# Patch pooling, token attention and mixture-of-experts feed-forward over images

A Trainium2 kernel in raw Bass, and a series of changes to it. Each change is traced through the code, then its result is given.

The images are taken in eight groups of sixteen, and the sync queue loads each group as 21 tiles of 128 partitions into the two slots of `xt`. VectorE, ScalarE and GpSimd each sum a share of the 14 patches of a tile, GpSimd into `row_sum`, from which VectorE finishes the sums in `pooled`, ordered by `x_in` and the summed and read semaphores. A preparation phase builds the masks, the transposed and split weights and the Gram matrix products in `blockG`. After it, the feed-forward of one group runs in 63 steps of chunk and expert, while the items of `PLAN` carry the next group through tokens, normalisation, attention and gates. Matrix rounds of these items alternate between the two `aux` banks, filled under `aux_full` and emptied under `aux_dve` or `aux_act`.

## The inputs

The reference program's inputs, by name, type and shape:

~~~text
x: float32 [128, 12, 224, 224]
L0_tok_channel_weights: float32 [12, 192]
L0_attn_proj_w: float32 [192, 192]
L0_attn_proj_b: float32 [192]
L0_ffn_gate_weight: float32 [8, 192]
L0_ffn_gate_bias: float32 [8]
L0_ffn_w1: float32 [8, 128, 192]
L0_ffn_w2: float32 [8, 192, 128]
L0_ffn_w3: float32 [8, 128, 192]
L0_ffn_sw1: float32 [128, 192]
L0_ffn_sw2: float32 [192, 128]
L0_ffn_sw3: float32 [128, 192]
~~~

## The kernel

This version passes the check below. Parts that the changes do not touch are left out, as marked.

~~~python
import concourse.bass as bass
from concourse import mybir
from concourse.alu_op_type import AluOpType as ALU
from contextlib import ExitStack
F32 = mybir.dt.float32
BF16 = mybir.dt.bfloat16
F32R = mybir.dt.float32r
ACT = mybir.ActivationFunctionType
AX = mybir.AxisListType
NB, CH, IMG, PATCH = 128, 12, 224, 16
NP = IMG // PATCH
TOK, NQ, D = NP * NP, 64, 192
NK = TOK - NQ
NE, INTER = 8, 128
EX = NE + 1
EPS = 1e-5
GB = 16
NG = NB // GB
CG = 3
HALF = NP // 2
HT = HALF * NP
UNITS = 2 * GB
UC, XC = CH + 2, CH
SPL = 3
ROW = IMG * PATCH
TILES = CG * HALF
SLOTS = 2
CHUNKS = [(True, 0, 512), (True, 512, 512), (False, 0, 512), (False, 2048, 64)]
CHUNKS += [(False, 512 * i, 512) for i in (1, 2, 3)]
TT = [(n + 127) // 128 for _, _, n in CHUNKS]
QCH = 2
EVAC = [sum((t + 1) // 2 for t in TT[QCH:c + 1]) for c in range(len(TT))]
KPAD = 2176
NCH = len(CHUNKS)
STEPS = NCH * EX
GT = 8 + 17
CWCOL = 1024 + GB * NK
SHARE = {"dve": (0, 7), "act": (7, 9), "pool": (9, NP)}
SHARE_K = {"dve": (0, 1), "act": (1, 8), "pool": (8, NP)}
SHARE0 = {"dve": (0, 8), "act": (8, 12), "pool": (12, NP)}
POOL_MAX = 6
ROWS = 3
PLAN = {
# ... lines 44 to 46 left out
    6: [("stats2", 0)],
    7: [("PHT", 0), ("VHw", 0), ("Uw", 0)],
    8: [("PHT", 1), ("VHT", 0), ("Uw", 1)],
    9: [("S", 0), ("S", 1), ("Uw", 2)],
    11: [("S", 2), ("VHw", 1)],
# ... lines 52 to 73 left out
    36: [("XT", 0), ("XT", 1)],
    37: [("x2", 3), ("X", 6)],
    38: [("x2", 4), ("X", 7)],
    39: [("XT", 2)],
    40: [("XT", 3)],
    41: [("GQ", 0)],
    42: [("GQ", 1), ("keyG", 0)],
    43: [("keyG", 1), ("G", 0)],
    59: [("C", 0), ("C", 1)],
    60: [("C", 2), ("C", 6)],
    61: [("C", 3), ("C", 4), ("C", 5)],
}
A_FIRST = 2
GATES = 40
for _s in range(14):
    PLAN[45 + _s] = [("gate", n) for n in range(3 * _s, min(GATES, 3 * _s + 3))] + PLAN.get(45 + _s, [])
ITEMS = [it for s in sorted(PLAN) for it in PLAN[s]]
PE_KINDS = ("tok", "V", "PHT", "VHT", "S", "U", "ET", "AH", "M", "X", "H", "XT", "GQ", "G", "C")
DVE_KINDS = ("tok", "H", "AH", "XT")
ROUNDS = [it for it in ITEMS if it[0] in PE_KINDS]
NR = len(ROUNDS)
R = {it: i for i, it in enumerate(ROUNDS)}
BYDVE = [sum(1 for it in ROUNDS[:i + 1] if it[0] in DVE_KINDS) for i in range(NR)]
BYACT = [i + 1 - BYDVE[i] for i in range(NR)]
S_IMGS = [(0, 3), (3, 3), (6, 2), (8, 3), (11, 3), (14, 2)]
LINKS = 61
LATE = {s: i for i, s in enumerate([4, 6, 8, 10, 12, 13, 16, 19, 22, 25, 29, 36, 38, 41, 46, 49, 52, 55, 58])}
EARLY = {0: 19, 1: 20}
LATE0 = {s: i for i, s in enumerate([4, 6, 8, 10, 12, 14, 16, 18, 20, 22, 25, 28, 31, 34, 38, 44, 47, 50, 53])}
def items_at(step):
    return PLAN.get(step, [])
def share(g, t):
    if g.k is None and (g.off == 0 or g.off == 1 and t < len(LATE)):
        return SHARE0
    among_keys = any(LATE[s] == t for s in LATE if s >= QCH * EX)
    return SHARE_K if among_keys else SHARE
def tiles_at(g, step, groups_left=2):
    found = []
    if groups_left >= 1 and step in EARLY:
        found.append((g.plus(1), EARLY[step]))
    late = LATE0 if g.off < 0 else LATE
    if groups_left >= 2 and step in late:
        found.append((g.plus(2), late[step]))
    return found
class G:
    def __init__(self, k, off):
        self.k, self.off = k, off
    def plus(self, n):
        return G(self.k, self.off + n)
    @property
    def par(self):
        return self.off % 2
    def num(self):
        return self.off if self.k is None else self.k * 2 + self.off
    def at(self, per_group, n):
        v = self.off * per_group + n
        return v if self.k is None else self.k * (2 * per_group) + v
    def slot(self, t):
        return (self.off * TILES + t) % SLOTS
    def landed(self, t):
        v = 16 * ((self.off * TILES + t) // SLOTS + 1)
        return v if self.k is None else self.k * (16 * 2 * TILES // SLOTS) + v
    def bank(self, r):
        return (self.off * NR + r) % 2
    def stored(self, c):
        def upto(g, c):
            n = 0
            for gg in range(g + 1):
                for cc in range(NCH if gg < g else c + 1):
                    if (gg + cc) % 2 == (g + c) % 2:
                        n += TT[cc]
            return n
        n = upto(self.off, c) * 16
        return n if self.k is None else self.k * (sum(TT) * 16) + n
    def before(self, c):
        return self.stored(c) - 16 * TT[c]
def wait(eng, sem, value):
    if not isinstance(value, int) or value > 0:
        eng.wait_ge(sem, value)
def build(nc, x, cw, proj_w, proj_b, gate_w, gate_b, w1, w2, w3, sw1, sw2, sw3, out):
    ctx = ExitStack()
    with ctx:
        def sb(name, shape, dt=F32):
            return ctx.enter_context(nc.sbuf_tensor(name, shape, dt))
        def sem(name):
            return ctx.enter_context(nc.semaphore(name))
# ... lines 160 to 187 left out
        HR = 3
# ... lines 189 to 191 left out
        V = sb("V", [HT, UNITS, CH + 1])
        val = sb("val", [HT, UNITS, CH + 1])
        res = sb("res", [HT, UNITS, CH + 1])
        stat = sb("stat", [HT, 8, UNITS])
        SPT = sb("SPT", [HT, UNITS, SPL, SPL, UC], BF16)
        PH = sb("PH", [HT, UNITS, 32])
        PHT = sb("PHT", [128, 2, 4, HT])
        VHT = sb("VHT", [128, 8, NQ])
        attw = sb("attw", [128, 8 * 128 + 8 * TOK + 16 * NQ])
        sums = sb("sums", [NQ, 4, GB])
        Asb = sb("Asb", [NQ, 2, 8 * CH])
        Msb = sb("Msb", [128, 2, 3 * D])
# ... lines 204 to 207 left out
        CS = sb("CS", [128, GT, SPL, NE], BF16)
# ... lines 209 to 212 left out
        E = attw[0:NQ, 1024:1024 + 8 * TOK].rearrange("p (b n) -> p b n", b=8)
        ET = attw[0:HT, 1024 + 8 * TOK:].rearrange("p (u q) -> p u q", u=16)
# ... lines 215 to 220 left out
        w2_natA = attw[:, 0:EX * INTER].rearrange("p (e i) -> p e i", e=EX)
        w2_natB = attw[0:64, EX * INTER:2 * EX * INTER].rearrange("p (e i) -> p e i", e=EX)
        WSP = tokT[0:CH, :, :].rearrange("p a b -> p (a b)")[:, 0:SPL * (2 * EX * INTER + NE)].rearrange(
            "p (s n) -> p s n", s=SPL)
        CSP = SPT[0:UC, :, :, :, :].rearrange("p a b c d -> p (a b c d)")[:, 0:SPL * D].rearrange("p (s n) -> p s n", s=SPL)
        pw_natA = h2q[:, 0, :]
        pw_natB = h2q[0:64, 1, :]
        g_nat = h2q[0:NE, 2, :]
        CWn = h2q[0:CH, 3, :]
        cres = h2q[0:UC, 4, :]
        CWcT = [rq[:, 0:3, :].rearrange("p a b -> p (a b)")[:, 0:CH], gs[:, 3, 0:CH]]
        G13 = sums[0:CH, :, :].rearrange("p a b -> p (a b)")[:, 0:CH + 1]
        rep = val[0:CH, :, :].rearrange("p a b -> p (a b)")[:, 0:CG * 128]
        repG = gs[:, :, :].rearrange("p a b -> p (a b)")[:, 0:CG * (CH + 1)].rearrange("p (k c) -> p k c", k=CG)
        bmask = PHT[:, 0, 0:CG, 0:UNITS]
        rmask = gt[0:8 * CH, 0, 0:8]
        wres = attw[0:CH, 2 * EX * INTER:2 * EX * INTER + 1024]
        bank = [ctx.enter_context(nc.psum_tensor(f"bank{i}", [128, 512], F32)) for i in range(8)]
        cw_ps, out_ps, aux = bank[3], bank[4:6], bank[6:8]
        def h_ps(step, k):
            return bank[(2 * step + k) % 3]
        assert 2 * STEPS % 3 == 0
        x_in = [sem(f"x_in{i}") for i in range(SLOTS)]
        dve_summed, act_summed, pool_summed = sem("dve_summed"), sem("act_summed"), sem("pool_summed")
        pool_read, tree_step, rows_used = sem("pool_read"), sem("tree_step"), sem("rows_used")
        h1_ready, h3_ready, cw_ready = sem("h1_ready"), sem("h3_ready"), sem("cw_ready")
        silu_done, gated_done, h_done = sem("silu_done"), sem("gated_done"), sem("h_done")
        l2_step, evac_dve, evac_act = sem("l2_step"), sem("evac_dve"), sem("evac_act")
        out_stored = [sem(f"out_stored{i}") for i in range(2)]
        aux_full, aux_dve, aux_act = sem("aux_full"), sem("aux_dve"), sem("aux_act")
        high_ready = sem("high_ready")
        dve_link, prep_link = sem("dve_link"), sem("prep_link")
        var_ready, rstd_ready = sem("var_ready"), sem("rstd_ready")
        ph_ready, vh_ready = sem("ph_ready"), sem("vh_ready")
        u_rep, x_rep = sem("u_rep"), sem("x_rep")
        max_ready, x2_ready, cs_ready = sem("max_ready"), sem("x2_ready"), sem("cs_ready")
        w_in, cw_in, pb_in, cwr_in, gb_in = sem("w_in"), sem("cw_in"), sem("pb_in"), sem("cwr_in"), sem("gb_in")
        const_done, prep_full, prep_dve, prep_act = sem("const_done"), sem("prep_full"), sem("prep_dve"), sem("prep_act")
        cwc_ready, cwx_split, w_split, wx_in, cwx_in = sem("cwc_ready"), sem("cwx_split"), sem("w_split"), sem("wx_in"), sem("cwx_in")
        ready = sem("ready")
        pool_link = sem("pool_link")
        pe_passed, dve_passed = sem("pe_passed"), sem("dve_passed")
        xv = x.rearrange("(g b) c (s i h) w -> g i (b c s) (h w)", b=GB, s=2, h=PATCH)
        def x_rows(num, t):
            k, i = t // HALF, t % HALF
            return xv[num, i, 128 * k:128 * k + 128, :]
        PREP = [("CWcT", 0), ("CWcT", 1), ("G", 0), ("gate", 0), ("repG", 0), ("gate", 1)]
        PREP += [("W0", i) for i in range(5)] + [("W1", i) for i in range(5)]
        PREP += [("Wc", i) for i in range(5)] + [("w2", i) for i in range(5)] + [("proj", 0), ("proj", 1)]
        WCOLS = 2 * EX * INTER
        def tiles_after(r):
            return [t for t in range(TILES) if min(len(PREP) - 1, 3 + t * 4 // 3) == r]
        P_AT = {it: i for i, it in enumerate(PREP)}
        P_DVE = [kind in ("W0", "W1", "gate") or i % 2 == 0 for i, (kind, _) in enumerate(PREP)]
        P_DVE_N = [sum(P_DVE[:i + 1]) for i in range(len(PREP))]
        P_ACT_N = [i + 1 - P_DVE_N[i] for i in range(len(PREP))]
        def w4(i):
            return 4 * i, min(4, 2 * EX - 4 * i)
        def wc(i):
            return 512 * i, min(512, WCOLS + NE - 512 * i)
        def prep_copies(r):
# ... lines 282 to 285 left out
            if kind == "G":
                return [(G13[:, 0:CH], ps[0:CH, 0:CH])]
            if kind == "repG":
                return [(repG, ps[:, 0:CG * (CH + 1)].rearrange("p (k c) -> p k c", k=CG))]
            if kind == "w2":
                k = min(2, EX - 2 * i)
# ... lines 292 to 296 left out
        def split_dst(r):
            kind, i = PREP[r]
            if kind == "gate":
                return NE, (gT0h if i == 0 else gT1s)[:, :], gT0l[:, :] if i == 0 else None
            a, k = w4(i)
            a, n = a * 128, k * 128
            return n, (WT0h if kind == "W0" else WT1s)[:, a:a + n], WT0l[:, a:a + n] if kind == "W0" else None
        block = ctx.enter_context(nc.Block())
        @block.sync
        def _(sp):
            sp.dma_start(CWn, cw).then_inc(cw_in, 16)
            sp.wait_ge(const_done, 1)
            sp.dma_start(CW14[CH + 1:UC, :], proj_b.rearrange("(a d) -> a d", a=1)).then_inc(pb_in, 16)
            for k, (w, shared) in enumerate(((w1, sw1), (w3, sw3))):
                sp.dma_start(w13_nat[:, k * EX:k * EX + NE, :], w.rearrange("e i d -> i e d")).then_inc(w_in, 16)
                sp.dma_start(w13_nat[:, k * EX + NE, :], shared).then_inc(w_in, 16)
            for nat, a, b in ((w2_natA, 0, 128), (w2_natB, 128, D)):
                sp.dma_start(nat[:, 0:NE, :], w2[:, a:b, :].rearrange("e d i -> d e i")).then_inc(w_in, 16)
                sp.dma_start(nat[:, NE, :], sw2[a:b, :]).then_inc(w_in, 16)
            sp.dma_start(pw_natA, proj_w[0:128, :]).then_inc(w_in, 16)
            sp.dma_start(pw_natB, proj_w[128:D, :]).then_inc(w_in, 16)
            sp.dma_start(g_nat, gate_w).then_inc(w_in, 16)
            sp.dma_start(gbias[:, :], gate_b.partition_broadcast(128)).then_inc(gb_in, 16)
            for t in range(SLOTS):
                sp.dma_start(xt[:, t, :], x_rows(0, t)).then_inc(x_in[t], 16)
            sp.wait_ge(cwc_ready, 1)
            for b in range(8):
                sp.dma_start(CWr_src[b * CH:(b + 1) * CH, :], CW14[0:CH, :]).then_inc(cwr_in, 16)
            sp.wait_ge(cwx_split, 1)
            for s in range(SPL):
                for q in range(SPL):
                    a = (s * SPL + q) * UC
                    sp.dma_start(CWx[a:a + UC, :], CSP[:, s, :]).then_inc(cwx_in, 16)
            def load(g, t):
                for s in (dve_summed, act_summed, pool_read):
                    wait(sp, s, g.at(TILES, t - SLOTS + 1))
                slot = g.slot(t)
                sp.dma_start(xt[:, slot, :], x_rows(g.num(), t)).then_inc(x_in[slot], 16)
            def store(g, c):
                query, col, n = CHUNKS[c]
                st = stage[:, (g.par + c) % 2, :, :]
                done = out_stored[(g.par + c) % 2]
                if query:
                    sp.wait_ge(evac_dve, g.at(4, 2 * c + 2))
                else:
                    sp.wait_ge(evac_act, g.at(EVAC[-1], EVAC[c]))
                og = out.rearrange("(g b) t d -> g b t d", b=GB)[g.num()]
                for t in range((n + 127) // 128):
                    if query:
                        b0 = (col + 128 * t) // NQ
                        dst = og[b0:b0 + 2, 0:NQ, :]
                    elif n == 512:
                        dst = og[4 * t:4 * t + 4, NQ + col // GB:NQ + col // GB + 32, :]
                    else:
                        dst = og[:, TOK - 4:TOK, :]
                    sp.dma_start(dst, st[0:min(n, 128), t, :]).then_inc(done, 16)
            def load_after(g, t):
                if t + SLOTS < TILES:
                    load(g, t + SLOTS)
                elif g.k is not None or g.off < NG - 1:
                    load(g.plus(1), t + SLOTS - TILES)
            def ffn_dma(g, left):
                for step in range(STEPS):
                    c, e = divmod(step, EX)
                    for gt_, t in tiles_at(g, step, left):
                        load_after(gt_, t)
                    if e == 3 and c > 0:
                        store(g, c - 1)
                store(g, NCH - 1)
# ... lines 366 to 370 left out
            ffn_dma(G(None, 0), 2)
            with sp.Fori(0, 2) as k:
                for off in (1, 2):
                    ffn_dma(G(k, off), 2)
# ... lines 375 to 377 left out
            for s in range(2):
                sp.wait_ge(out_stored[s], sum(TT) * 16 * NG // 2)
        @block.gpsimd
        def _(pool):
            links = [0]
            def link(ins):
                links[0] += 1
                ins.then_inc(pool_link, 1)
                pool.wait_ge(pool_link, links[0])
            nc.gpsimd.memset(CW14[:, :], 1.0).then_inc(const_done, 1)
            link(nc.gpsimd.memset(ident[:, :], 0.0))
            link(nc.gpsimd.affine_select(out=ident[:, :], in_=ident[:, :], compare_op=ALU.not_equal, fill=1.0,
                                         base=0, pattern=[[-1, 128]], channel_multiplier=1))
            nc.gpsimd.tensor_copy(identb[:, :], ident[:, :]).then_inc(const_done, 1)
            nc.gpsimd.memset(mhalf[:, :], -0.5)
            link(nc.gpsimd.memset(rep, 0.0))
            link(nc.gpsimd.affine_select(out=rep.rearrange("p (b c s) -> p b c s", b=GB, c=CH),
                                         in_=rep.rearrange("p (b c s) -> p b c s", b=GB, c=CH),
                                         compare_op=ALU.not_equal, fill=1.0, base=0,
                                         pattern=[[0, GB], [-1, CH], [0, 2]], channel_multiplier=1))
            link(nc.gpsimd.memset(bmask, 0.0))
            for c in range(CH):
                link(nc.gpsimd.affine_select(out=bmask.rearrange("p k (s b) -> p k s b", s=2),
                                             in_=bmask.rearrange("p k (s b) -> p k s b", s=2),
                                             compare_op=ALU.not_equal, fill=1.0, base=-2 * c,
                                             pattern=[[128, CG], [-1, 2], [-2 * CH, GB]], channel_multiplier=1))
            link(nc.gpsimd.memset(rmask, 1.0))
            link(nc.gpsimd.affine_select(out=rmask, in_=rmask, compare_op=ALU.is_ge, fill=0.0, base=0,
                                         pattern=[[-CH, 8]], channel_multiplier=1))
            link(nc.gpsimd.affine_select(out=rmask, in_=rmask, compare_op=ALU.is_ge, fill=0.0, base=CH - 1,
                                         pattern=[[CH, 8]], channel_multiplier=-1))
            link(nc.gpsimd.memset(sel[:, :, :], 0.0))
            for s in range(SPL):
                link(nc.gpsimd.affine_select(out=sel[:, :, :], in_=sel[:, :, :], compare_op=ALU.not_equal, fill=1.0,
                                             base=-NE * s, pattern=[[-1, NE], [0, 128]], channel_multiplier=1))
            for i in range(NE):
                nc.gpsimd.memset(order8[:, i:i + 1], float(NE - i))
            nc.gpsimd.memset(Wx[:, :], 0.0)
            link(nc.gpsimd.memset(keymask[:, :], 1.0))
            link(nc.gpsimd.memset(keymask[0:NQ, 0:GB], 0.0))
            nc.gpsimd.memset(PH[:, :, :], 0.0).then_inc(const_done, 1)
            def pool_tile(g, t, a, b):
                n = (b - a) * PATCH
                src = xt[:, g.slot(t), :].rearrange("p (h w) -> p h w", h=PATCH)[:, :, a * PATCH:b * PATCH]
                kh = kh_sum[:, :, 0:n]
                def add(step, out, in0, in1):
                    nc.gpsimd.tensor_tensor(out=out, in0=in0, in1=in1, op=ALU.add).then_inc(tree_step, 1)
                    pool.wait_ge(tree_step, g.at(2 * TILES, 2 * t + step))
                pool.wait_ge(x_in[g.slot(t)], g.landed(t))
                wait(pool, pool_summed, g.at(TILES, t))
                nc.gpsimd.tensor_tensor(out=kh, in0=src[:, 0:8, :], in1=src[:, 8:16, :],
                                        op=ALU.add).then_inc(pool_read, 1)
                pool.wait_ge(pool_read, g.at(TILES, t + 1))
                add(1, kh[:, 0:4, :], kh[:, 0:4, :], kh[:, 4:8, :])
                add(2, kh[:, 0:2, :], kh[:, 0:2, :], kh[:, 2:4, :])
                wait(pool, rows_used, g.at(TILES, t - ROWS + 1))
                nc.gpsimd.tensor_tensor(out=row_sum[:, t % ROWS, 0:n], in0=kh[:, 0, :], in1=kh[:, 1, :],
                                        op=ALU.add).then_inc(pool_summed, 1)
            def item(g, kind, i):
                if kind == "stats":
                    pool.wait_ge(var_ready, g.at(3, 1))
                    nc.gpsimd.tensor_tensor(out=stat[:, 1, :], in0=stat[:, 0, :], in1=mhalf[0:HT, :],
                                            op=ALU.pow).then_inc(rstd_ready, 1)
                elif kind == "stats2":
                    pool.wait_ge(var_ready, g.at(3, 2))
                    nc.gpsimd.tensor_tensor(out=stat[:, 4, :], in0=stat[:, 3, :], in1=mhalf[0:HT, :],
                                            op=ALU.pow).then_inc(rstd_ready, 1)
                elif kind == "x2" and i == 0:
                    pool.wait_ge(var_ready, g.at(3, 3))
                    nc.gpsimd.tensor_tensor(out=rq[:, 1, :], in0=rq[:, 0, :], in1=mhalf[:, 0:8],
                                            op=ALU.pow).then_inc(rstd_ready, 1)
            def step_pool(g, step, left):
                for gt_, t in tiles_at(g, step, left):
                    pool_tile(gt_, t, *share(gt_, t)["pool"])
                if left:
                    for kind, i in items_at(step):
                        item(g.plus(1), kind, i)
            def ffn_pool(g, left):
                for step in range(STEPS):
                    step_pool(g, step, left)
# ... lines 458 to 469 left out
        def _(act):
            def prep(r):
                act.wait_ge(prep_full, r + 1)
                kind, i = PREP[r]
                if kind == "Wc":
                    n = wc(i)[1]
                    if i >= 2:
                        act.wait_ge(w_split, i - 1)
                    nc.scalar.copy(wres[:, 512:512 + n], aux[r % 2][0:CH, 0:n]).then_inc(prep_act, 1)
                else:
                    for o, src in prep_copies(r):
                        nc.scalar.copy(o, src).then_inc(prep_act, 1)
            def act_tile(g, t, a, b, last_part=True):
                act.wait_ge(x_in[g.slot(t)], g.landed(t))
                if t == 0:
                    wait(act, aux_full, g.at(NR, R[("V", 0)] + 1 - NR))
                src = xt[:, g.slot(t), :].rearrange("p (h j w) -> p h j w", h=PATCH, j=NP)
                for j in range(a, b):
                    at = (t % HALF) * NP + j
                    last = nc.scalar.activation(src[:, :, j, :], src[:, :, j, :], ACT.Copy,
                                                accum_out=pooled[:, t // HALF, at:at + 1])
                if last_part:
                    last.then_inc(act_summed, 1)
# ... lines 493 to 504 left out
            def item(g, kind, i):
# ... lines 506 to 513 left out
                elif kind == "PHT":
                    nc.scalar.copy(PHT[:, i, :, :].rearrange("p b t -> p (b t)"), ps[:, 0:4 * HT]).then_inc(aux_act, 1)
                elif kind == "VHT":
                    nc.scalar.copy(VHT[:, :, :].rearrange("p b q -> p (b q)"), ps[:, :]).then_inc(aux_act, 1)
# ... lines 518 to 548 left out
            def keys_out(dst, src, i):
                nc.scalar.copy(dst[:, 0:2048].rearrange("p (c b k) -> p b c k", c=4, b=GB)[:, 2 * i:2 * i + 2, :, :],
                               src[:, :, 0:128].rearrange("p b (c k) -> p b c k", c=4))
                return nc.scalar.copy(dst[:, 2048:2112].rearrange("p (b k) -> p b k", b=GB)[:, 2 * i:2 * i + 2, :],
                                      src[:, :, 128:NK])
            def evacuate(g, c):
                n = CHUNKS[c][2]
                act.wait_ge(l2_step, g.at(STEPS, (c + 1) * EX))
                wait(act, out_stored[(g.par + c) % 2], g.before(c))
                st = stage[:, (g.par + c) % 2, :, :].rearrange("p t d -> p (t d)")
                if n == 512:
                    for b in range(2):
                        nc.scalar.copy(st[:, 2 * D * b:2 * D * b + 2 * D], out_ps[b][:, 0:2 * D]).then_inc(evac_act, 1)
                else:
                    nc.scalar.copy(st[0:n, 0:D], out_ps[0][0:n, 0:D]).then_inc(evac_act, 1)
            def step_act(g, step, left):
                for gt_, t in tiles_at(g, step - 1, left) if step > 0 else []:
                    a, b = share(gt_, t)["act"]
                    if b - a > 4:
                        act_tile(gt_, t, a + 4, b)
                for gt_, t in tiles_at(g, step, left):
                    a, b = share(gt_, t)["act"]
                    act_tile(gt_, t, a, min(b, a + 4), b - a <= 4)
                if left:
                    for kind, i in items_at(step):
                        item(g.plus(1), kind, i)
# ... lines 575 to 597 left out
        def _(dve):
# ... lines 599 to 601 left out
            def plink(ins):
                plinks[0] += 1
                ins.then_inc(prep_link, 1)
                dve.wait_ge(prep_link, plinks[0])
            def dve_tile(g, t, lo, hi):
                dve.wait_ge(x_in[g.slot(t)], g.landed(t))
                if t == 0:
                    wait(dve, aux_full, g.at(NR, R[("V", 0)] + 1 - NR))
                src = xt[:, g.slot(t), :].rearrange("p (h j w) -> p j h w", h=PATCH, j=NP)
                at = (t % HALF) * NP
                v.tensor_reduce(out=pooled[:, t // HALF, at + lo:at + hi], in_=src[:, lo:hi, :, :],
                                axis=AX.XY, op=ALU.add).then_inc(dve_summed, 1)
            def finish_rows(g, t, lo, hi):
                dve.wait_ge(pool_summed, g.at(TILES, t + 1))
                at = (t % HALF) * NP
                v.tensor_reduce(out=pooled[:, t // HALF, at + lo:at + hi],
                                in_=row_sum[:, t % ROWS, 0:(hi - lo) * PATCH].rearrange("p (j w) -> p j w", w=PATCH),
                                axis=AX.X, op=ALU.add).then_inc(rows_used, 1)
            def dve_sums(g, t):
                dve_tile(g, t, *share(g, t)["dve"])
                if t > 0:
                    finish_rows(g, t - 1, *share(g, t - 1)["pool"])
# ... lines 624 to 629 left out
            plink(v.tensor_scalar(G13[:, CH:CH + 1], sums[0:CH, 1, 0:1], 1.0 / D, None, ALU.mult))
            v.tensor_scalar(CW14[0:CH, :], CWn, G13[:, CH:CH + 1], None, ALU.subtract).then_inc(cwc_ready, 1)
            dve.wait_ge(cwc_ready, 1)
            dve.wait_ge(pb_in, 16)
# ... lines 634 to 637 left out
            def split_w(i, src):
                a, n = wc(i)
                plink(v.tensor_copy(WSP[:, 0, a:a + n], src))
                plink(v.tensor_tensor(out=src, in0=src, in1=WSP[:, 0, a:a + n], op=ALU.subtract))
                plink(v.tensor_copy(WSP[:, 1, a:a + n], src))
                v.tensor_tensor(out=WSP[:, 2, a:a + n], in0=src, in1=WSP[:, 1, a:a + n],
                                op=ALU.subtract).then_inc(w_split, 1)
            def prep(r):
# ... lines 646 to 659 left out
                    if low is None:
                        high, low, ps = high[64:128], high[64:128], ps[64:128]
                    v.tensor_tensor(out=low, in0=ps[:, 0:n], in1=high.bitcast(F32), op=ALU.subtract).then_inc(prep_dve, 1)
                else:
                    for o, i in prep_copies(r):
                        v.tensor_copy(o, i).then_inc(prep_dve, 1)
                if PREP[r][0] == "repG":
                    dve.wait_ge(prep_dve, P_DVE_N[r])
                    dve.wait_ge(const_done, 3)
                    for k in range(CG):
                        plink(v.tensor_tensor(
                            out=blockG[:, k, :].rearrange("p (u c) -> p u c", u=UNITS),
                            in0=bmask[:, k, :].unsqueeze(2).to_broadcast([128, UNITS, CH + 1]),
                            in1=repG[:, k, :].unsqueeze(1).to_broadcast([128, UNITS, CH + 1]), op=ALU.mult))
            def spread_cwc():
                dve.wait_ge(cwr_in, 16 * 8)
                for b in range(8):
                    plink(v.tensor_scalar(CWr[0:8 * CH, :, b // 2, 64 * (b % 2):64 * (b % 2) + 64],
                                          CWr_src.rearrange("p (i r) -> p r i", r=3), rmask[:, b:b + 1], None, ALU.mult))
                dve.wait_ge(cwx_in, 9 * 16)
                plink(v.memset(SPT[:, :, :, :, :].rearrange("p a b c d -> p (a b c d)"), 0.0))
                plink(v.memset(SPT[0:NQ, 0:GB, 0, 0, CH + 1:UC], 1.0))
            for r in range(len(PREP)):
                if P_DVE[r]:
                    prep(r)
# ... lines 685 to 696 left out
            def link(g, ins):
                links[0] += 1
                ins.then_inc(dve_link, 1)
                dve.wait_ge(dve_link, g.at(LINKS, links[0]))
            def split3(g, part, src, n, done):
                if part == 1:
                    link(g, v.tensor_copy(SPT[:, :, 0, 0, 0:n], src))
                    link(g, v.tensor_tensor(out=res[:, :, 0:n], in0=src, in1=SPT[:, :, 0, 0, 0:n], op=ALU.subtract))
                else:
                    link(g, v.tensor_copy(SPT[:, :, 0, 1, 0:n], res[:, :, 0:n]))
                    link(g, v.tensor_tensor(out=SPT[:, :, 0, 2, 0:n], in0=res[:, :, 0:n], in1=SPT[:, :, 0, 1, 0:n],
                                            op=ALU.subtract))
                    for r in (1, 2):
                        v.tensor_copy(SPT[:, :, r, :, :].rearrange("p u s c -> p u (s c)"),
                                      SPT[:, :, 0, :, :].rearrange("p u s c -> p u (s c)")).then_inc(done, 1)
            def item(g, kind, i):
                if kind in DVE_KINDS:
                    r = R[(kind, i)]
                    ps = aux[g.bank(r)]
                    dve.wait_ge(aux_full, g.at(NR, r + 1))
                if kind == "fin":
                    finish_rows(g, TILES - 1, *share(g, TILES - 1)["pool"])
                elif kind == "tok":
                    v.tensor_copy(Ptok[:, :, :].rearrange("p (s b) c -> p s b c", s=2),
                                  ps[0:HT, 0:CG * 128].rearrange("p (b c s) -> p s b c", b=GB, c=CH)).then_inc(aux_dve, 1)
                elif kind == "stats":
                    links[0] = 0
                    dve.wait_ge(aux_dve, g.at(BYDVE[-1], BYDVE[R[("tok", 0)]]))
                    dve.wait_ge(aux_act, g.at(BYACT[-1], BYACT[R[("V", 0)]]))
                    link(g, v.tensor_tensor(out=val[:, :, 0:CH], in0=Ptok[:, :, :], in1=V[:, :, 0:CH], op=ALU.mult))
                    link(g, v.tensor_reduce(out=stat[:, 2, :], in_=val[:, :, 0:CH], axis=AX.X, op=ALU.add))
                    link(g, v.tensor_scalar(stat[:, 2, :], stat[:, 2, :], 1.0 / D, 0.0, ALU.mult, ALU.max))
                    v.tensor_scalar(stat[:, 0, :], stat[:, 2, :], EPS, None, ALU.add).then_inc(var_ready, 1)
                elif kind == "stats2":
                    dve.wait_ge(rstd_ready, g.at(3, 1))
                    link(g, v.tensor_tensor(out=stat[:, 5, :], in0=stat[:, 1, :], in1=keymask[:, :], op=ALU.mult))
                    link(g, v.tensor_scalar(stat[:, 5, :], stat[:, 5, :], 1.0, None, ALU.add))
# ... lines 734 to 736 left out
                    wait(dve, aux_full, g.at(NR, R[("AH", 1)] + 1 - NR))
                    v.tensor_tensor(out=PH[:, :, 0:CH], in0=Ptok[:, :, :],
                                    in1=stat[:, 1, :].unsqueeze(2).to_broadcast([HT, UNITS, CH]),
                                    op=ALU.mult).then_inc(ph_ready, 1)
                elif kind == "VHw":
                    if i == 1:
                        dve.wait_ge(aux_full, g.at(NR, R[("VHT", 0)] + 1))
                    for q in range(2):
                        src = V[0:NQ, 8 * i + 4 * q:8 * i + 4 * q + 4, 0:CH]
                        dst = attw[0:NQ, 512 * q:512 * q + 640].rearrange("p (m n) -> p m n", m=4)[:, :, 0:CH]
                        ins = v.scalar_tensor_tensor(out=dst, in0=src, scalar=float(D // 12) ** -0.5,
                                                     in1=stat[0:NQ, 1, 8 * i + 4 * q:8 * i + 4 * q + 4].unsqueeze(2)
                                                     .to_broadcast([NQ, 4, CH]), op0=ALU.mult, op1=ALU.mult)
                    ins.then_inc(vh_ready, 1)
                elif kind == "Uw" and i == 0:
                    wait(dve, aux_full, g.at(NR, R[("X", 7)] + 1 - NR))
                    link(g, v.tensor_tensor(out=val[:, :, 0:CH], in0=Ptok[:, :, :],
                                            in1=stat[:, 5, :].unsqueeze(2).to_broadcast([HT, UNITS, CH]), op=ALU.mult))
                    link(g, v.tensor_copy(val[:, :, CH:CH + 1], V[:, :, CH:CH + 1]))
                elif kind == "Uw":
                    split3(g, i, val[:, :, :], CH + 1, u_rep)
                elif kind == "Xw" and i == 0:
                    dve.wait_ge(rstd_ready, g.at(3, 2))
                    link(g, v.tensor_tensor(out=stat[:, 7, :], in0=stat[:, 4, :], in1=stat[:, 5, :], op=ALU.mult))
                    link(g, v.tensor_tensor(out=val[:, :, 0:CH], in0=Ptok[:, :, :],
                                            in1=stat[:, 7, :].unsqueeze(2).to_broadcast([HT, UNITS, CH]), op=ALU.mult))
                elif kind == "Xw":
# ... lines 764 to 766 left out
                elif kind == "S_max":
# ... lines 768 to 770 left out
                    v.tensor_reduce(out=sums[:, 0, b0:b0 + nb],
                                    in_=aux[g.bank(r)][0:NQ, 0:nb * NK].rearrange("p (b k) -> p b k", b=nb),
                                    axis=AX.X, op=ALU.max, negate=True).then_inc(max_ready, 1)
                elif kind == "AH":
                    link(g, v.reciprocal(sums[:, 2, 8 * i:8 * i + 8], sums[:, 1, 8 * i:8 * i + 8]))
                    v.tensor_tensor(out=Asb[:, i, :].rearrange("p (b c) -> p b c", b=8),
                                    in0=ps[0:NQ, 0:8 * CH].rearrange("p (b c) -> p b c", b=8),
                                    in1=sums[:, 2, 8 * i:8 * i + 8].unsqueeze(2).to_broadcast([NQ, 8, CH]),
                                    op=ALU.mult).then_inc(aux_dve, 1)
                elif kind == "H":
                    v.bn_stats(bst[:, i, 0:6], ps[:, 0:D])
                    v.tensor_copy(h2q[:, i, :], ps[:, 0:D]).then_inc(aux_dve, 1)
                elif kind == "x2" and i == 0:
                    dve.wait_ge(aux_dve, g.at(BYDVE[-1], BYDVE[R[("H", 7)]]))
                    dve.sem_inc(dve_passed, 1)
                    for t in range(8):
# ... lines 787 to 797 left out
                elif kind == "XT":
# ... lines 799 to 801 left out
                    v.tensor_tensor(out=low[:, 512 * q:512 * q + 512], in0=ps[:, :],
                                    in1=high[:, 512 * q:512 * q + 512].bitcast(F32), op=ALU.subtract).then_inc(aux_dve, 1)
                elif kind == "gate":
                    gates(g, i)
# ... lines 806 to 812 left out
                def over(x, n):
                    return x.unsqueeze(2).to_broadcast([128, GT, n])
                def order(n):
                    return order8[:, NE - n:NE].unsqueeze(1).to_broadcast([128, GT, n])
# ... lines 817 to 907 left out
            def step_dve(g, step, left, skip=0):
                if left:
                    for kind, i in items_at(step)[skip:]:
                        item(g.plus(1), "S_max" if kind == "S" else kind, i)
                for gt_, t in tiles_at(g, step, left):
                    dve_sums(gt_, t)
            def evacuate(g, c):
                dve.wait_ge(l2_step, g.at(STEPS, (c + 1) * EX))
                wait(dve, out_stored[(g.par + c) % 2], g.before(c))
                for b in range(2):
                    v.tensor_tensor(out=stage[:, (g.par + c) % 2, 2 * b:2 * b + 2, :],
                                    in0=out_ps[b][:, 0:2 * D].rearrange("p (t d) -> p t d", t=2),
                                    in1=h2q[:, 4 * c + 2 * b:4 * c + 2 * b + 2, :], op=ALU.add).then_inc(evac_dve, 1)
# ... lines 921 to 956 left out
        def _(pe):
            mm = nc.tensor.matmul
            pe.wait_ge(const_done, 2)
            for r, (kind, i) in enumerate(PREP):
# ... lines 961 to 963 left out
                if kind == "CWcT":
                    pe.wait_ge(cwc_ready, 1)
                    n = 128 if i == 0 else 64
                    last = nc.tensor.transpose(ps[0:n, 0:CH], CW14[0:CH, 128 * i:128 * i + n], ident[0:CH, 0:CH])
                    if i == 1:
                        last = mm(ps[64:128, 0:CH], CW14[0:CH, 128:D], ident[0:CH, 0:CH], start=True, stop=True)
                elif kind == "G":
                    pe.wait_ge(prep_dve, 1)
                    pe.wait_ge(prep_act, 1)
                    mm(ps[0:CH, 0:CH], CWcT[0], CWcT[0], start=True, stop=False)
                    last = mm(ps[0:CH, 0:CH], CWcT[1][0:64], CWcT[1][0:64], start=False, stop=True)
                elif kind == "repG":
                    pe.wait_ge(prep_dve, P_DVE_N[P_AT[("G", 0)]])
                    pe.wait_ge(const_done, 3)
                    for k in range(CG):
                        last = mm(ps[:, k * (CH + 1):(k + 1) * (CH + 1)], rep[:, 128 * k:128 * k + 128], G13, start=True, stop=True)
                elif kind == "gate":
                    pe.wait_ge(w_in, 11 * 16)
                    n = 128 if i == 0 else 64
                    last = nc.tensor.transpose(ps[0:n, 0:NE], g_nat[:, 128 * i:128 * i + n], ident[0:NE, 0:NE])
                    if i == 1:
                        last = mm(ps[64:128, 0:NE], g_nat[:, 128:D], ident[0:NE, 0:NE], start=True, stop=True)
                elif kind == "W0":
                    a, k = w4(i)
                    for j in range(k):
                        last = nc.tensor.transpose(ps[:, 128 * j:128 * j + 128], w13_nat[:, a + j, 0:128], ident[:, :])
                elif kind == "W1":
                    a, k = w4(i)
                    for j in range(k):
                        nc.tensor.transpose(ps[0:64, 128 * j:128 * j + 128], w13_nat[:, a + j, 128:D], ident[:, :])
                        last = mm(ps[64:128, 128 * j:128 * j + 128], w13_nat[:, a + j, 128:D], ident[:, :],
                                  start=True, stop=True)
                elif kind == "Wc":
                    pe.wait_ge(prep_dve, P_DVE_N[P_AT[("W1", 4)]])
                    a, n = wc(i)
                    m = min(n, WCOLS - a)
                    for lo, hi, parts in ((0, m, [w[:, a:a + m] for w in (WT0h, WT0l, WT1s)]),
                                          (m, n, [w[:, :] for w in (gT0h, gT0l, gT1s)])):
                        if lo < hi:
                            for q in range(3):
                                last = mm(ps[0:CH, lo:hi], CWcT[q // 2], parts[q].bitcast(F32), start=(q == 0), stop=(q == 2))
                elif kind == "w2":
                    for j in range(min(2, EX - 2 * i)):
# ... lines 1007 to 1018 left out
            def products(o, left, right):
                for q in range(len(left)):
                    ins = mm(o, left[q], right[q], start=(q == 0), stop=(q == len(left) - 1))
                return ins
            def item(g, kind, i):
# ... lines 1024 to 1047 left out
                if dve_rounds is not None:
                    wait(pe, aux_dve, g.at(BYDVE[-1], dve_rounds))
                if kind == "tok":
                    for s in (dve_summed, act_summed, rows_used):
# ... lines 1052 to 1167 left out
            def ffn_pe(g, left):
                for step in range(STEPS):
# ... lines 1170 to 1187 left out
                    if e < NE:
                        wait(pe, h_done, g.at(NCH * NE, c * NE + e))
                        at = col if query else 1024 + col
                        mm(cw_ps[:, 0:n], sel[:, e, :], cwT[:, at:at + n], start=True, stop=True).then_inc(cw_ready, 1)
                    if left:
                        for kind, i in items_at(step):
# ... lines 1194 to 1205 left out
INS = ["x", "L0_tok_channel_weights", "L0_attn_proj_w", "L0_attn_proj_b", "L0_ffn_gate_weight", "L0_ffn_gate_bias",
       "L0_ffn_w1", "L0_ffn_w2", "L0_ffn_w3", "L0_ffn_sw1", "L0_ffn_sw2", "L0_ffn_sw3"]
def kernel(**inputs):
# ... lines 1209 to 1213 left out
    for name in INS:
        a = np.ascontiguousarray(inputs[name])
        arrays[f"in_{name}"] = a
        args.append(nc.dram_tensor(f"in_{name}", a.shape, mybir.dt.from_np(a.dtype), kind="ExternalInput").ap())
    out = nc.dram_tensor("out_0", (NB, TOK, D), F32, kind="ExternalOutput").ap()
# ... lines 1219 to 1222 left out
~~~

## The check

Each version is built for the chip and then run in the instruction-level simulator with its race detector on. The run must end, and the outputs must be finite and agree with the reference within bounds. A version can fail by a data race (a PSUM bank conflict among them), a semaphore race, a deadlock, NaN or inf, wrong values, a read of memory that it has not written, or a refusal by the build. The simulator fills memory that was never written with NaN and refuses most reads of bytes that still belong to an earlier tile.

## Change 1, to the kernel above

~~~diff
--- before.py
+++ after.py
@@ -401,11 +401,6 @@
                                              in_=bmask.rearrange("p k (s b) -> p k s b", s=2),
                                              compare_op=ALU.not_equal, fill=1.0, base=-2 * c,
                                              pattern=[[128, CG], [-1, 2], [-2 * CH, GB]], channel_multiplier=1))
-            link(nc.gpsimd.memset(rmask, 1.0))
-            link(nc.gpsimd.affine_select(out=rmask, in_=rmask, compare_op=ALU.is_ge, fill=0.0, base=0,
-                                         pattern=[[-CH, 8]], channel_multiplier=1))
-            link(nc.gpsimd.affine_select(out=rmask, in_=rmask, compare_op=ALU.is_ge, fill=0.0, base=CH - 1,
-                                         pattern=[[CH, 8]], channel_multiplier=-1))
             link(nc.gpsimd.memset(sel[:, :, :], 0.0))
             for s in range(SPL):
                 link(nc.gpsimd.affine_select(out=sel[:, :, :], in_=sel[:, :, :], compare_op=ALU.not_equal, fill=1.0,
~~~

The change deletes the three linked gpsimd instructions, one `memset` and two `affine_select`, that write the mask `rmask`. Two things are to be checked: whether each wait in `link` on `pool_link` still names a count that the remaining instructions reach, and whether every element of `rmask` that `spread_cwc` reads as a scalar has been written with the mask's value by then.

`link` raises `links[0]` by one, attaches one `pool_link` increment to the instruction and waits for `links[0]`. Deleting three calls removes three increments and three waits together, so each remaining call still waits for its own number. `const_done` is raised by the `CW14` memset, the `identb` copy and the `PH` memset, all of which stay, so the waits for 1, 2 and 3 are still met.

`rmask` is `gt[0:8 * CH, 0, 0:8]`, 96 partitions by 8 elements. The deleted `memset` gave every one of these a first value, and the two selects cut it to ones in eight blocks of 12 rows. The pool program now goes from `bmask` straight to `sel`, and none of its constants touches `gt`.

`spread_cwc` still multiplies by `rmask[:, b:b + 1]` for `b` from 0 to 7. At `b = 0` VectorE reads column 0 of `gt` on 96 partitions as its scalar, and those bytes hold no value yet. `CWr` would be built from values that the kernel never wrote.

Verdict: it reads memory that it has not written, or goes out of bounds.

Result: the version read memory that it had not written, or went out of bounds.

~~~text
RuntimeError: Attempt to read data for sbuf tensor gt (id: 55) accessed memory that's uninitialized
~~~

## Change 2, to the kernel above

~~~diff
--- before.py
+++ after.py
@@ -230,9 +230,9 @@
         cres = h2q[0:UC, 4, :]
         CWcT = [rq[:, 0:3, :].rearrange("p a b -> p (a b)")[:, 0:CH], gs[:, 3, 0:CH]]
         G13 = sums[0:CH, :, :].rearrange("p a b -> p (a b)")[:, 0:CH + 1]
-        rep = val[0:CH, :, :].rearrange("p a b -> p (a b)")[:, 0:CG * 128]
+        rep = val[0:CH, :, :].rearrange("p a b -> p (a b)")[:, 0:CG * 128].rearrange("p (k n) -> p k n", k=CG)
         repG = gs[:, :, :].rearrange("p a b -> p (a b)")[:, 0:CG * (CH + 1)].rearrange("p (k c) -> p k c", k=CG)
-        bmask = PHT[:, 0, 0:CG, 0:UNITS]
+        bmask = PHT[:, 0, 0, 0:UNITS]
         rmask = gt[0:8 * CH, 0, 0:8]
         wres = attw[0:CH, 2 * EX * INTER:2 * EX * INTER + 1024]
         bank = [ctx.enter_context(nc.psum_tensor(f"bank{i}", [128, 512], F32)) for i in range(8)]
@@ -260,10 +260,7 @@
         ready = sem("ready")
         pool_link = sem("pool_link")
         pe_passed, dve_passed = sem("pe_passed"), sem("dve_passed")
-        xv = x.rearrange("(g b) c (s i h) w -> g i (b c s) (h w)", b=GB, s=2, h=PATCH)
-        def x_rows(num, t):
-            k, i = t // HALF, t % HALF
-            return xv[num, i, 128 * k:128 * k + 128, :]
+        xv = x.rearrange("(g b) (k c) (s i h) w -> g k i b (c s) (h w)", b=GB, k=CG, s=2, h=PATCH)
         PREP = [("CWcT", 0), ("CWcT", 1), ("G", 0), ("gate", 0), ("repG", 0), ("gate", 1)]
         PREP += [("W0", i) for i in range(5)] + [("W1", i) for i in range(5)]
         PREP += [("Wc", i) for i in range(5)] + [("w2", i) for i in range(5)] + [("proj", 0), ("proj", 1)]
@@ -318,7 +315,7 @@
             sp.dma_start(g_nat, gate_w).then_inc(w_in, 16)
             sp.dma_start(gbias[:, :], gate_b.partition_broadcast(128)).then_inc(gb_in, 16)
             for t in range(SLOTS):
-                sp.dma_start(xt[:, t, :], x_rows(0, t)).then_inc(x_in[t], 16)
+                sp.dma_start(xt[:, t, :], xv[0, t // HALF, t % HALF]).then_inc(x_in[t], 16)
             sp.wait_ge(cwc_ready, 1)
             for b in range(8):
                 sp.dma_start(CWr_src[b * CH:(b + 1) * CH, :], CW14[0:CH, :]).then_inc(cwr_in, 16)
@@ -331,7 +328,7 @@
                 for s in (dve_summed, act_summed, pool_read):
                     wait(sp, s, g.at(TILES, t - SLOTS + 1))
                 slot = g.slot(t)
-                sp.dma_start(xt[:, slot, :], x_rows(g.num(), t)).then_inc(x_in[slot], 16)
+                sp.dma_start(xt[:, slot, :], xv[g.num(), t // HALF, t % HALF]).then_inc(x_in[slot], 16)
             def store(g, c):
                 query, col, n = CHUNKS[c]
                 st = stage[:, (g.par + c) % 2, :, :]
@@ -390,17 +387,18 @@
                                          base=0, pattern=[[-1, 128]], channel_multiplier=1))
             nc.gpsimd.tensor_copy(identb[:, :], ident[:, :]).then_inc(const_done, 1)
             nc.gpsimd.memset(mhalf[:, :], -0.5)
-            link(nc.gpsimd.memset(rep, 0.0))
-            link(nc.gpsimd.affine_select(out=rep.rearrange("p (b c s) -> p b c s", b=GB, c=CH),
-                                         in_=rep.rearrange("p (b c s) -> p b c s", b=GB, c=CH),
-                                         compare_op=ALU.not_equal, fill=1.0, base=0,
-                                         pattern=[[0, GB], [-1, CH], [0, 2]], channel_multiplier=1))
+            for k in range(CG):
+                link(nc.gpsimd.memset(rep[:, k, :], 0.0))
+                link(nc.gpsimd.affine_select(out=rep[:, k, :].rearrange("p (b c s) -> p b c s", b=GB, c=4),
+                                             in_=rep[:, k, :].rearrange("p (b c s) -> p b c s", b=GB, c=4),
+                                             compare_op=ALU.not_equal, fill=1.0, base=-4 * k,
+                                             pattern=[[0, GB], [-1, 4], [0, 2]], channel_multiplier=1))
             link(nc.gpsimd.memset(bmask, 0.0))
-            for c in range(CH):
-                link(nc.gpsimd.affine_select(out=bmask.rearrange("p k (s b) -> p k s b", s=2),
-                                             in_=bmask.rearrange("p k (s b) -> p k s b", s=2),
+            for c in range(4):
+                link(nc.gpsimd.affine_select(out=bmask.rearrange("p (s b) -> p s b", s=2),
+                                             in_=bmask.rearrange("p (s b) -> p s b", s=2),
                                              compare_op=ALU.not_equal, fill=1.0, base=-2 * c,
-                                             pattern=[[128, CG], [-1, 2], [-2 * CH, GB]], channel_multiplier=1))
+                                             pattern=[[-1, 2], [-8, GB]], channel_multiplier=1))
             link(nc.gpsimd.memset(rmask, 1.0))
             link(nc.gpsimd.affine_select(out=rmask, in_=rmask, compare_op=ALU.is_ge, fill=0.0, base=0,
                                          pattern=[[-CH, 8]], channel_multiplier=1))
@@ -669,7 +667,7 @@
                     for k in range(CG):
                         plink(v.tensor_tensor(
                             out=blockG[:, k, :].rearrange("p (u c) -> p u c", u=UNITS),
-                            in0=bmask[:, k, :].unsqueeze(2).to_broadcast([128, UNITS, CH + 1]),
+                            in0=bmask.unsqueeze(2).to_broadcast([128, UNITS, CH + 1]),
                             in1=repG[:, k, :].unsqueeze(1).to_broadcast([128, UNITS, CH + 1]), op=ALU.mult))
             def spread_cwc():
                 dve.wait_ge(cwr_in, 16 * 8)
@@ -717,8 +715,11 @@
                 if kind == "fin":
                     finish_rows(g, TILES - 1, *share(g, TILES - 1)["pool"])
                 elif kind == "tok":
-                    v.tensor_copy(Ptok[:, :, :].rearrange("p (s b) c -> p s b c", s=2),
-                                  ps[0:HT, 0:CG * 128].rearrange("p (b c s) -> p s b c", b=GB, c=CH)).then_inc(aux_dve, 1)
+                    for k in range(CG):
+                        ins = v.tensor_copy(
+                            Ptok[:, :, 4 * k:4 * k + 4].rearrange("p (s b) c -> p s b c", s=2),
+                            ps[0:HT, 128 * k:128 * k + 128].rearrange("p (b c s) -> p s b c", b=GB, c=4))
+                    ins.then_inc(aux_dve, 1)
                 elif kind == "stats":
                     links[0] = 0
                     dve.wait_ge(aux_dve, g.at(BYDVE[-1], BYDVE[R[("tok", 0)]]))
@@ -976,7 +977,7 @@
                     pe.wait_ge(prep_dve, P_DVE_N[P_AT[("G", 0)]])
                     pe.wait_ge(const_done, 3)
                     for k in range(CG):
-                        last = mm(ps[:, k * (CH + 1):(k + 1) * (CH + 1)], rep[:, 128 * k:128 * k + 128], G13, start=True, stop=True)
+                        last = mm(ps[:, k * (CH + 1):(k + 1) * (CH + 1)], rep[:, k, :], G13, start=True, stop=True)
                 elif kind == "gate":
                     pe.wait_ge(w_in, 11 * 16)
                     n = 128 if i == 0 else 64
~~~

The change regroups the image loads so that each tile holds four channels of all sixteen images, and rewrites `rep`, `bmask` and the `tok` copy for it. Two things are to be checked: whether `dma_start` fills the 128 partitions of `xt[:, slot, :]` from an `xv` slice in `b`, `c`, `s` order, and whether `rep`, `bmask` and the `tok` copy all follow that order.

`xt[:, slot, :]` is 128 by 3584, and a slice of `xv` has axes 16, 8 and 3584. In `x`, `s` steps 7 · 16 · 224 = 25088 elements and `c` steps 50176, so `(c s)` is one axis of step 25088. Row order fills partition 8b + 2c + s with channel 4k + c. `store` likewise pairs a 128-row side with a 2 by 64 one.

`rep[:, k, :]` takes 1 where p - 4k - c is zero, which is row 4k + c. `bmask` takes 1 where p = 8b + 2c + s, at unit 16s + b; no `k` enters, so one mask serves all three products of `blockG`. The `tok` copy moves column 128k + 8b + 2c + s to unit 16s + b, channel 4k + c. All three agree with the load.

The copies write disjoint channels, and the third carries the only `aux_dve` increment, one per round. The Trainium skill's page "PSUM — Partial Sum Buffer" gives VectorE's queue as strict FIFO and attached increments as firing on completion. `VHw` in the passing kernel likewise signals `vh_ready` for its two instructions from the last one alone. `rep` and `bmask` now use 11 `link` calls, each waiting for its own count.

Verdict: it passes the check.

Result: the version passed the check.

## Change 3, on top of change 2

~~~diff
--- before.py
+++ after.py
@@ -715,11 +715,8 @@
                 if kind == "fin":
                     finish_rows(g, TILES - 1, *share(g, TILES - 1)["pool"])
                 elif kind == "tok":
-                    for k in range(CG):
-                        ins = v.tensor_copy(
-                            Ptok[:, :, 4 * k:4 * k + 4].rearrange("p (s b) c -> p s b c", s=2),
-                            ps[0:HT, 128 * k:128 * k + 128].rearrange("p (b c s) -> p s b c", b=GB, c=4))
-                    ins.then_inc(aux_dve, 1)
+                    v.tensor_copy(Ptok[:, :, :].rearrange("p (s b) c -> p s b c", s=2),
+                                  ps[0:HT, 0:CG * 128].rearrange("p (b c s) -> p s b c", b=GB, c=CH)).then_inc(aux_dve, 1)
                 elif kind == "stats":
                     links[0] = 0
                     dve.wait_ge(aux_dve, g.at(BYDVE[-1], BYDVE[R[("tok", 0)]]))
~~~

The change merges the three `tok` copies from `ps` to `Ptok` into one, which reads all 384 columns as image, channel and half with `c=CH`. Two things are to be checked: whether the columns of `ps` lie in that order given how `xv` fills the partitions of `xt`, and whether `aux_dve` still rises once per `tok` round, as `BYDVE` counts.

In the version it starts from, `xv` puts `k` outside `b`, so partition 8b + 2c + s of block `k` holds image `b`, channel 4k + c, half `s`. Column 128k + 8b + 2c + s of `ps` belongs to that row. The merged view reads column 24b + 2c + s as image `b`, channel `c`. Column 8 is image 1, channel 0, and is stored as image 0, channel 4. Column 128 is image 0, channel 4, and is stored as image 5, channel 4.

One copy with one `then_inc(aux_dve, 1)` gives one increment for the `tok` round, which is what `BYDVE` counts, so the wait in `stats` is met.

`bmask` and `rep` still follow the eight-row order, so `V` belongs to the right token and `Ptok` to another. The sum of their products in `stats` has no fixed sign; a negative one is cut to 0 by `ALU.max`, and `EPS` alone to the power of -0.5 gives 316. `stat[:, 5, :]` rises to 317 and multiplies into `stat[:, 7, :]`. The key tokens arrive unnormalised at the gate, whose 25 · 8 = 200 columns in an `aux` bank go through ScalarE and overflow.

Verdict: it produces NaN or inf.

Result: the version produced NaN or inf.

~~~text
NonfiniteError: dt.float32@bank6_set:[[512, 128], [1, 200]]_acted has 4258 nonfinite elements, 16.6328125%
~~~
